# A change to a kernel

A Trainium2 kernel in Tile for eight cores. Each change is traced through the code before it is run; then its result is given, and at the end why.

## The reference

~~~python
import numpy as np
import jax
import jax.numpy as jnp
def _softmax(x, axis=-1):
    return jax.nn.softmax(x, axis=axis)
def _gelu(x):
    return jax.nn.gelu(x, approximate=True)
def _silu(x):
    return jax.nn.silu(x)
def _sigmoid(x):
    return jax.nn.sigmoid(x)
def _layernorm(x, axis=-1, eps=1e-05):
    m = jnp.mean(x, axis=axis, keepdims=True)
    v = jnp.var(x, axis=axis, keepdims=True)
    return (x - m) / jnp.sqrt(v + eps)
def _scatter_add(tgt, idx, src, axis=0):
    return tgt.at[idx].add(src)
def _segment_sum(src, seg, n):
    return jax.ops.segment_sum(src, seg, n)
kernel_name = 'mk_rec_standalone_d1_rec_r8_d2d4fa'
def setup_float32(seed: int=0):
    np.random.seed(seed)
    _w = jnp.asarray
    def _rec_inputs():
        import jax
        import jax.numpy as jnp
        _rk = jax.random.key(0)
        r_x = -0.000292821 + 1.00034 * jax.random.normal(jax.random.fold_in(_rk, 1), (512, 64, 64), jnp.float32)
        return r_x
    r_x = _rec_inputs()
    def _L0_rec_setup():
        import jax, jax.numpy as jnp
        import numpy as np
        B, F, D = (1024, 64, 64)
        key = jax.random.key(0)
        ks = jax.random.split(key, 7)
        return {'x': jax.random.normal(ks[0], (B, F, D), dtype=jnp.float32), 'W1': jax.random.normal(ks[1], (F, F * F), dtype=jnp.float32) * 0.02, 'b1': jax.random.normal(ks[2], (F,), dtype=jnp.float32) * 0.02, 'W2': jax.random.normal(ks[3], (F, F * F), dtype=jnp.float32) * 0.02, 'b2': jax.random.normal(ks[4], (F,), dtype=jnp.float32) * 0.02, 'Wfc': jax.random.normal(ks[5], (1, 2 * F), dtype=jnp.float32) * 0.02, 'bfc': jax.random.normal(ks[6], (1,), dtype=jnp.float32) * 0.02}
    _L0_rec_all = _L0_rec_setup()
    _L0_rec_in = {k: v for k, v in _L0_rec_all.items() if k in ('W1', 'b1', 'W2', 'b2', 'Wfc', 'bfc')}
    del _L0_rec_all
    return {'r_x': r_x, 'L0_rec_W1': _L0_rec_in['W1'], 'L0_rec_b1': _L0_rec_in['b1'], 'L0_rec_W2': _L0_rec_in['W2'], 'L0_rec_b2': _L0_rec_in['b2'], 'L0_rec_Wfc': _L0_rec_in['Wfc'], 'L0_rec_bfc': _L0_rec_in['bfc']}
def reference_float32(r_x, L0_rec_W1, L0_rec_b1, L0_rec_W2, L0_rec_b2, L0_rec_Wfc, L0_rec_bfc):
    import jax
    import jax.numpy as jnp
    def _L0_rec_ref(x, W1, b1, W2, b2, Wfc, bfc):
        import jax, jax.numpy as jnp
        import numpy as np
        B, F, D = (1024, 64, 64)
        b_, f0, d = x.shape
        x0 = x[:, :, None, :]
        h = x
        xs = []
        for W, b in ((W1, b1), (W2, b2)):
            z = (x0 * h[:, None, :, :]).reshape(b_, f0 * f0, d)
            h = jax.nn.relu(jnp.einsum('oc,bcd->bod', W, z) + b[None, :, None])
            xs.append(h)
        pooled = jnp.sum(jnp.concatenate(xs, axis=1), axis=2)
        return pooled @ Wfc.T + bfc
    y = _L0_rec_ref(r_x, L0_rec_W1, L0_rec_b1, L0_rec_W2, L0_rec_b2, L0_rec_Wfc, L0_rec_bfc)
    return y
_drawn_inputs = setup_float32
def setup_float32(seed=0):
    import zlib
    import numpy as np
    out = dict(_drawn_inputs(seed))
    spreads = {}
    factors = {'L0_rec_b2': 4.598}
    for name, (base, spread) in spreads.items():
        noise = np.random.default_rng([zlib.crc32(name.encode()), seed]).standard_normal(out[name].shape)
        drawn = base * np.exp(spread * noise) if base else spread * noise
        out[name] = jnp.asarray(drawn.astype(out[name].dtype))
    for name, factor in factors.items():
        out[name] = (out[name] * factor).astype(out[name].dtype)
    return out
def setup_inputs():
    return {k: jnp.asarray(v).astype(jnp.bfloat16) for k, v in setup_float32(0).items()}
def reference(**inputs):
    out = reference_float32(**{k: v.astype(jnp.float32) for k, v in inputs.items()})
    return jax.tree.map(lambda v: v.astype(jnp.bfloat16), out)
~~~

## The kernel

This version passes the check below.

~~~python
import contextlib
import ml_dtypes
import numpy as np
import concourse.bass as bass
import concourse.tile as tile
from concourse import mybir
BF = mybir.dt.bfloat16
F32 = mybir.dt.float32
AF = mybir.ActivationFunctionType
ALU = mybir.AluOpType
ET = mybir.EngineType
CHUNKS = [(0, 0, 128)] + [(k, 256 * k, 256) for k in range(1, 8)] + [(0, 128, 128)]
NCH = len(CHUNKS)
POOL_TILES = (2, 2, 2, 2)
BATCH_A = ((0, 1), (2, 3))
BATCH_C = ((0, 2), (1, 3))
BATCH_D = ((0, 3), (1, 2))
def input_shard_spec():
    return {"r_x": (("core_a", "core_b", "hbm"), None, None)}
def off_rows(c, cp, a2):
    return [(16 * c + 8 * a2 + r, 16 * cp + q) for q in range(16) for r in range(8)]
def within_rows(grp, part):
    o = 32 * grp
    if part == 0:
        return [(o + 16 * c + u, o + 16 * c + 8 + v) for c in range(2) for u in range(8) for v in range(8)]
    rows = [(o + 16 * c + 8 * h + u, o + 16 * c + 8 * h + 4 + v)
            for h in range(2) for c in range(2) for u in range(4) for v in range(4)]
    rows += [(o + 16 * c + 4 * m + u, o + 16 * c + 4 * m + 2 + v)
             for u in range(2) for c in range(2) for m in range(4) for v in range(2)]
    rows += [(o + 2 * m, o + 2 * m + 1) for m in range(16)]
    return rows + [None] * 16
def tiles():
    ts = [off_rows(*BATCH_A[g], a2) for g in range(2) for a2 in range(2)]
    ts += [within_rows(g, p) for g in range(2) for p in range(2)]
    ts += [off_rows(*BATCH_C[g], a2) for g in range(2) for a2 in range(2)]
    ts += [off_rows(*BATCH_D[g], a2) for g in range(2) for a2 in range(2)]
    return ts
def constants():
    ts = tiles()
    sel4 = np.zeros((4, 32, 4, 128), np.float32)
    sel2 = np.zeros((2, 64, 8, 128), np.float32)
    selt = np.zeros((128, 16, 64), np.float32)
    for t, rows in enumerate(ts):
        for m, pr in enumerate(rows):
            for i in pr or ():
                selt[m, t, i] = -1.0
                if t >= 8:
                    sel2[:, i, t - 8, m] = 1.0
                else:
                    grp, kind = (t // 2) % 2, 2 * (t // 4) + t % 2
                    sel4[grp::2, i - 32 * grp, kind, m] = 1.0
    bf = ml_dtypes.bfloat16
    ident = np.concatenate([np.eye(64), np.eye(64)], 0)
    return (sel4.reshape(128, 4, 128).astype(bf), sel2.reshape(128, 8, 128).astype(bf),
            selt.astype(bf), ident.astype(bf))
def kernel(tc, ins, outs):
    nc = tc.nc
    x, W1, b1, W2, b2, Wfc, bfc = (ins[k] for k in (
        "r_x", "L0_rec_W1", "L0_rec_b1", "L0_rec_W2", "L0_rec_b2", "L0_rec_Wfc", "L0_rec_bfc"))
    out = outs[0]
    sel4_d, sel2_d, selt_d, id_d = (
        nc.inline_tensor(v, name=n) for v, n in zip(constants(), ("sel4_c", "sel2_c", "selt_c", "id_c")))
    with contextlib.ExitStack() as es:
        cp = es.enter_context(tc.sbuf_pool(name="const", bufs=1))
        xp = es.enter_context(tc.sbuf_pool(name="xp", bufs=3))
        hp = es.enter_context(tc.sbuf_pool(name="hp", bufs=3))
        zp = es.enter_context(tc.sbuf_pool(name="zp", bufs=3))
        zsp = es.enter_context(tc.sbuf_pool(name="zsp", bufs=8))
        dp = es.enter_context(tc.tile_pool(name="dp", bufs=1, space=bass.MemoryType.DRAM))
        accp = es.enter_context(tc.psum_pool(name="accp", bufs=1))
        sqp = es.enter_context(tc.psum_pool(name="sqp", bufs=3))
        es.enter_context(tc.manual_schedule(engines={ET.PE, ET.Activation, ET.DVE, ET.Pool, ET.SP}))
        xs = cp.tile([128, 2048], BF, name="xs")
        xh = cp.tile([128, 2, 2, 2048], BF, name="xh")
        sel4 = cp.tile([128, 4, 128], BF, name="sel4")
        sel2 = cp.tile([128, 8, 128], BF, name="sel2")
        selt = cp.tile([128, 16, 64], BF, name="selt")
        ident = cp.tile([128, 64], BF, name="ident")
        wn = cp.tile([128, 4096], BF, name="wn")
        wp1 = cp.tile([64, 16, 128], BF, name="wp1")
        wdg = cp.tile([64, 64], BF, name="wdg")
        wp2 = cp.tile([128, 4096], BF, name="wp2")
        w1t = cp.tile([128, 16, 64], BF, name="w1t")
        w1d = cp.tile([128, 4, 64], BF, name="w1d")
        w2t = cp.tile([128, 32, 64], BF, name="w2t")
        wsq = cp.tile([128, 2, 2, 64], BF, name="wsq")
        bias = cp.tile([128, 2], BF, name="bias")
        wf = cp.tile([64, 2], BF, name="wf")
        wfp = cp.tile([64, 2, 15], BF, name="wfp")
        bfct = cp.tile([8, 1], BF, name="bfct")
        y = cp.tile([8, 8], F32, name="y")
        mine = cp.tile([8, 8], BF, name="mine")
        every = cp.tile([8, 8, 8], BF, name="every")
        hall = [cp.tile([64, 2, 2 * n], BF, name=f"hall{k}") for k, (_, _, n) in enumerate(CHUNKS)]
        scr = [dp.tile([8, 8, 2, n], BF, name=f"scr{k}") for k, (_, _, n) in enumerate(CHUNKS)]
        xv = x[:, :, :].rearrange("(g b) i d -> g i b d", g=2)
        def load_xs(eng, c0, n):
            for g in range(2):
                eng.dma_start(xs[64 * g:64 * g + 64, c0:c0 + n].rearrange("i (b d) -> i b d", d=64),
                              xv[g, :, c0 // 64:(c0 + n) // 64, :])
        def store_scr(k):
            _, c0, n = CHUNKS[k]
            for g in range(2):
                nc.sync.dma_start(scr[k][:, :, g, :].rearrange("r a n -> a r n"), xs[64 * g:64 * g + 64, c0:c0 + n])
        X = [None] * NCH
        H = [None] * NCH
        def load_x(k):
            n = CHUNKS[k][2]
            X[k] = xp.tile([128, 8, 2 * n], BF, name="X")
            src = scr[k][:, :, :, :].rearrange("r a g n -> r (a g n)").unsqueeze(0).to_broadcast([16, 8, 16 * n])
            nc.sync.dma_start(X[k][:].rearrange("p a n -> p (a n)"), src)
        def load_xh(eng, c0, n):
            for b in range(2):
                for g in range(2):
                    p0 = 64 * g + 16 * (b + 2)
                    eng.dma_start(xh[:, b, g, c0:c0 + n], xs[p0:p0 + 16, c0:c0 + n].unsqueeze(1).to_broadcast([16, 8, n]))
        load_xs(nc.sync, 0, 128)
        nc.sync.dma_start(wn[0:64, :], W1[:, :])
        load_xs(nc.sync, 256, 256)
        store_scr(0)
        nc.sync.dma_start(sel2[:], sel2_d[:, :, :])
        load_x(0)
        nc.sync.dma_start(wn[64:128, :], W2[:, :])
        store_scr(1)
        load_xs(nc.sync, 512, 1536)
        load_x(1)
        load_xs(nc.sync, 128, 128)
        nc.gpsimd.dma_start(sel4[:], sel4_d[:, :, :])
        nc.gpsimd.dma_start(ident[:], id_d[:, :])
        nc.gpsimd.dma_start(selt[:], selt_d[:, :, :])
        for g in range(2):
            nc.gpsimd.dma_start(bias[64 * g:64 * g + 64, 0:1], b1[:].unsqueeze(1))
        nc.vector.memset(wp1[:, 4:8, :], 0.0)
        nc.vector.memset(wsq[:], 0.0)
        nc.vector.memset(wfp[:], 0.0)
        def flat(base, dims):
            ap = wn[0:64, 0:1]
            return bass.AP(tensor=ap.tensor, offset=ap.offset + base, ap=[list(ap.ap[0])] + [[s, n] for s, n in dims])
        def padd(eng, t, lo, i0, j0, di, dj, shape):
            n = int(np.prod(shape))
            o_ = wp1[:, t:, :].rearrange("o t m -> o (t m)")[:, lo:lo + n]
            nm = "abc"[:len(shape)]
            o_ = o_.rearrange(f"o ({' '.join(nm)}) -> o {' '.join(nm)}", **dict(zip(nm, shape)))
            d1 = [(64 * i + j, s) for i, j, s in zip(di, dj, shape)]
            d2 = [(64 * j + i, s) for i, j, s in zip(di, dj, shape)]
            eng.tensor_tensor(o_, flat(64 * i0 + j0, d1), flat(64 * j0 + i0, d2), op=ALU.add)
        def sym_off(t0, pairs):
            for n_, (c, cp_) in enumerate(pairs):
                padd(nc.vector, t0 + 2 * n_, 0, 16 * c, 16 * cp_, (8, 0, 1), (0, 1, 0), (2, 16, 8))
        def sym_within(eng):
            for g in range(2):
                o = 32 * g
                padd(eng, 4 + 2 * g, 0, o, o + 8, (16, 1, 0), (16, 0, 1), (2, 8, 8))
                for h in range(2):
                    padd(eng, 5 + 2 * g, 32 * h, o + 8 * h, o + 8 * h + 4, (16, 1, 0), (16, 0, 1), (2, 4, 4))
                for u in range(2):
                    padd(eng, 5 + 2 * g, 64 + 16 * u, o + u, o + 2, (16, 4, 0), (16, 4, 1), (2, 4, 2))
                padd(eng, 5 + 2 * g, 96, o, o + 1, (2,), (2,), (16,))
        def prep_w1(half):
            ps = sqp.tile([128, 2, 512], F32, name="sq")
            psv = ps[:, 0, :].rearrange("p (t o) -> p t o", o=64)
            for t in range(8):
                nc.tensor.matmul(psv[:, t, :], lhsT=wp1[:, 8 * half + t, :], rhs=ident[0:64, :], start=True, stop=True)
            nc.vector.tensor_scalar(w1t[:, 8 * half:8 * half + 8, :], psv, 0.5, None, op0=ALU.mult)
            if half:
                nc.vector.tensor_copy(w1d[:], psv[:, 4:8, :])
        def prep_wsq():
            ps = sqp.tile([128, 2, 512], F32, name="sq")
            for g in range(2):
                for v, ts in enumerate((range(12), range(12, 16))):
                    cps = ps[64 * g:64 * g + 64, g, 64 * v:64 * v + 64]
                    for t in ts:
                        nc.tensor.matmul(cps, lhsT=selt[:, t, :], rhs=w1t[:, t, :], start=(t == ts[0]),
                                         stop=(v == 1 and t == ts[-1]))
                    if v == 0:
                        nc.tensor.matmul(cps, lhsT=wdg[:], rhs=ident[0:64, :], start=False, stop=True)
                nc.vector.tensor_copy(wsq[64 * g:64 * g + 64, :, g, :],
                                      ps[64 * g:64 * g + 64, g, 0:128].rearrange("p (v o) -> p v o", v=2))
        def prep_w2_perm(b):
            v2 = wn[64:128, :].rearrange("o (a r b q) -> o a b q r", r=8, a=8, q=16, b=4)
            nc.vector.tensor_copy(
                wp2[64:128, 1024 * b:1024 * b + 1024].rearrange("o (a q r) -> o a q r", a=8, q=16), v2[:, :, b])
        def prep_w2_t(h, eng):
            ps = sqp.tile([128, 2, 512], F32, name="sq")
            psv = ps[:].rearrange("p g n -> p (g n)").rearrange("p (t o) -> p t o", o=64)
            for t in range(16):
                tt = 16 * h + t
                nc.tensor.matmul(psv[:, t, :], lhsT=wp2[64:128, tt * 128:(tt + 1) * 128], rhs=ident[64:128, :],
                                 start=True, stop=True)
            eng(w2t[:, 16 * h:16 * h + 16, :], psv)
        acc1 = [None] * NCH
        acc2 = [None] * NCH
        PS, ZS, XQ, ZD, Z = {}, {}, {}, {}, {}
        def adds(k, bt):
            _, c0, n = CHUNKS[k]
            PS[k, bt] = [sqp.tile([128, 2, 512], F32, name="sq") for _ in range(2)]
            for t2 in range(2):
                if bt < 2:
                    for g in range(2):
                        for grp in range(2):
                            p0 = 64 * g + 32 * grp
                            nc.tensor.matmul(PS[k, bt][g][:, grp, t2 * n:(t2 + 1) * n],
                                             lhsT=sel4[p0:p0 + 32, 2 * bt + t2, :], rhs=xs[p0:p0 + 32, c0:c0 + n],
                                             start=True, stop=True, tile_position=(p0, 0))
                else:
                    for grp in range(2):
                        for g in range(2):
                            nc.tensor.matmul(PS[k, bt][g][:, grp, t2 * n:(t2 + 1) * n],
                                             lhsT=sel2[64 * g:64 * g + 64, 4 * (bt - 2) + 2 * grp + t2, :],
                                             rhs=xs[64 * g:64 * g + 64, c0:c0 + n], start=True, stop=True)
        def squares(k, bt):
            n = CHUNKS[k][2]
            ZS[k, bt] = [zsp.tile([128, 2, 2 * n], BF, name="zs") for _ in range(2)]
            for g in range(2):
                nc.scalar.activation(ZS[k, bt][g][:], PS[k, bt][g][:, :, 0:2 * n], AF.Square)
        def contr1(k, bt):
            n = CHUNKS[k][2]
            if bt == 0:
                acc1[k] = accp.tile([128, 512], F32, name="acc1")
            for grp in range(2):
                for t2 in range(2):
                    for g in range(2):
                        nc.tensor.matmul(acc1[k][64 * g:64 * g + 64, 0:n], lhsT=w1t[:, 4 * bt + 2 * grp + t2, :],
                                         rhs=ZS[k, bt][g][:, grp, t2 * n:(t2 + 1) * n],
                                         start=(bt == 0 and grp == 0 and t2 == 0), stop=False)
        def xsquare(k):
            _, c0, n = CHUNKS[k]
            XQ[k] = zsp.tile([128, n], BF, name="xq", bufs=3)
            nc.vector.tensor_tensor(XQ[k][:], xs[:, c0:c0 + n], xs[:, c0:c0 + n], op=ALU.mult)
        def contr_sq(k, both, stop):
            n = CHUNKS[k][2]
            vs = (0, 1) if both else (0,)
            for v in vs:
                for g in range(2):
                    nc.tensor.matmul(acc1[k][64 * g:64 * g + 64, 0:n], lhsT=wsq[:, v, g, :], rhs=XQ[k][:],
                                     start=False, stop=(stop and v == vs[-1]))
        def direct(k):
            _, c0, n = CHUNKS[k]
            ZD[k] = zsp.tile([128, 4, 2, n], BF, name="zdir", bufs=2)
            for grp, (c, cp_) in enumerate(BATCH_D):
                nc.vector.tensor_tensor(
                    ZD[k][:, 2 * grp:2 * grp + 2], X[k][:, 2 * c:2 * c + 2].rearrange("p a (g n) -> p a g n", g=2),
                    xh[:, cp_ - 2, :, c0:c0 + n].unsqueeze(1).to_broadcast([128, 2, 2, n]), op=ALU.mult)
        def contr_dir(k):
            n = CHUNKS[k][2]
            for t in range(4):
                for g in range(2):
                    nc.tensor.matmul(acc1[k][64 * g:64 * g + 64, 0:n], lhsT=w1d[:, t, :], rhs=ZD[k][:, t, g, :],
                                     start=False, stop=(t == 3))
        def evac(l, k):
            n = CHUNKS[k][2]
            acc = (acc1, acc2)[l][k]
            for g in range(2):
                nc.scalar.activation(hall[k][:, l, g * n:(g + 1) * n], acc[64 * g:64 * g + 64, 0:n], AF.Relu,
                                     bias=bias[64 * g:64 * g + 64, l:l + 1])
        def load_h(k):
            n = CHUNKS[k][2]
            H[k] = hp.tile([128, 4, 2 * n], BF, name="H")
            for b in range(4):
                nc.sync.dma_start(H[k][:, b, :], hall[k][16 * b:16 * b + 16, 0, :].unsqueeze(1).to_broadcast([16, 8, 2 * n]))
        def products(k, b):
            n = CHUNKS[k][2]
            npl = POOL_TILES[b]
            nd = 8 - npl
            zd = zp.tile([128, 8, 2 * n], BF, name="zd")
            zg = zp.tile([128, 2, 2 * n], BF, name="zg")
            Z[k, b] = (zd, zg)
            h = H[k][:, b, :].unsqueeze(1)
            nc.gpsimd.tensor_tensor(zg[:, 0:npl], X[k][:, nd:8], h.to_broadcast([128, npl, 2 * n]), op=ALU.mult)
            nc.vector.tensor_tensor(zd[:, 0:nd], X[k][:, 0:nd], h.to_broadcast([128, nd, 2 * n]), op=ALU.mult)
        def contr2(k, b):
            n = CHUNKS[k][2]
            nd = 8 - POOL_TILES[b]
            if b == 0:
                acc2[k] = accp.tile([128, 512], F32, name="acc2")
            for a in range(8):
                z = Z[k, b][0][:, a] if a < nd else Z[k, b][1][:, a - nd]
                for g in range(2):
                    nc.tensor.matmul(acc2[k][64 * g:64 * g + 64, 0:n], lhsT=w2t[:, b * 8 + a, :],
                                     rhs=z[:, g * n:(g + 1) * n], start=(b == 0 and a == 0), stop=(b == 3 and a == 7))
        def finish1(k):
            evac(0, k)
            load_h(k)
            if k + 2 < NCH:
                store_scr(k + 2)
                load_x(k + 2)
        sym_off(0, BATCH_A)
        sym_within(nc.gpsimd)
        sym_off(8, BATCH_C)
        sym_off(12, BATCH_D)
        nc.vector.tensor_copy(wdg[:], flat(0, [(65, 64)]))
        adds(0, 0)
        squares(0, 0)
        prep_w1(0)
        adds(0, 1)
        squares(0, 1)
        prep_w1(1)
        adds(0, 2)
        squares(0, 2)
        contr1(0, 0)
        contr1(0, 1)
        xsquare(0)
        adds(0, 3)
        squares(0, 3)
        prep_wsq()
        contr1(0, 2)
        contr1(0, 3)
        contr_sq(0, True, True)
        load_xh(nc.gpsimd, 256, 256)
        for g in range(2):
            nc.gpsimd.dma_start(bias[64 * g:64 * g + 64, 1:2], b2[:].unsqueeze(1))
        for l in range(2):
            nc.gpsimd.dma_start(wf[:, l:l + 1], Wfc[0, 64 * l:64 * l + 64].unsqueeze(1))
        nc.gpsimd.dma_start(bfct[:], bfc[:].unsqueeze(0).to_broadcast([8, 1]))
        finish1(0)
        load_xh(nc.sync, 512, 1536)
        load_xh(nc.sync, 128, 128)
        def l1_item(k, s):
            if s < 3:
                adds(k, s)
                squares(k, s)
                if s == 0:
                    xsquare(k)
            else:
                direct(k)
        def l1_contr(k, s):
            if s < 3:
                contr1(k, s)
                if s == 2:
                    contr_sq(k, False, False)
            else:
                contr_dir(k)
                finish1(k)
        for b in range(4):
            prep_w2_perm(b)
        l1_item(1, 0)
        prep_w2_t(0, nc.vector.tensor_copy)
        l1_item(1, 1)
        l1_contr(1, 0)
        prep_w2_t(1, nc.vector.tensor_copy)
        l1_item(1, 2)
        l1_contr(1, 1)
        l1_item(1, 3)
        l1_contr(1, 2)
        prev1, prev2 = (1, 3), None
        for l in range(2):
            nc.vector.tensor_copy(wfp[:, l, 7:8], wf[:, l:l + 1])
        for k in range(NCH):
            for b in range(4):
                if k + 2 < NCH:
                    l1_item(k + 2, b)
                if prev1:
                    l1_contr(*prev1)
                prev1 = (k + 2, b) if k + 2 < NCH else None
                products(k, b)
                if prev2:
                    contr2(*prev2)
                    if prev2[1] == 3:
                        evac(1, prev2[0])
                prev2 = (k, b)
        contr2(*prev2)
        evac(1, prev2[0])
        pl = sqp.tile([128, 2, 512], F32, name="sq")
        seq = [(0, k) for k in range(1, NCH)] + [(0, 0)] + [(1, k) for k in range(NCH)]
        for n_, (l, k) in enumerate(seq):
            row, c0, n = CHUNKS[k]
            o = pl[0:8, 0, :].rearrange("p (g n) -> p g n", g=2)[:, :, c0 % 256:c0 % 256 + n]
            nc.tensor.matmul(o, lhsT=wfp[:, l, 7 - row:15 - row],
                             rhs=hall[k][:, l, :].rearrange("p (g n) -> p g n", g=2),
                             start=(n_ == 0), stop=(n_ == len(seq) - 1))
        nc.vector.tensor_reduce(y[:], pl[0:8, 0, :].rearrange("p (b d) -> p b d", d=64), axis=mybir.AxisListType.X, op=ALU.add)
        nc.vector.tensor_scalar(mine[:], y[:], bfct[:], None, op0=ALU.add)
        with tc.collective(replica_groups=[list(range(8))], shared_outs=[every[:]], sems=1) as cc:
            (recv,) = cc.sems
            cc.remote_dma_broadcast_einops(every[:], mine[:], remote_sem=recv, repeat="R p f -> S p R f")
            cc.wait_inc(recv, 16, acquire=[every[:]])
        nc.sync.dma_start(out[:, 0].rearrange("(rg k b) -> k rg b", k=8, b=4), every[:].rearrange("k r (g b) -> k (r g) b", g=2))
~~~

## The check

Each version is built for the chip and then run in the instruction-level simulator with its race detector on. The run must end, and the outputs must be finite and agree with the reference within bounds. A version can fail by a data race, a semaphore race, a deadlock, NaN or inf, wrong values, a read of memory that it has not written, or a refusal by the build. The simulator fills memory that was never written with NaN and refuses most reads of bytes that still belong to an earlier tile. Tile gives a tile its slot at its first write; tiles of one tag take their slots in the order in which the code first writes them, while other ready work may be reordered; a deadlock over slots is found when the kernel is built.

## Change 1, to the kernel above

~~~diff
--- before.py
+++ after.py
@@ -9,8 +9,10 @@
 AF = mybir.ActivationFunctionType
 ALU = mybir.AluOpType
 ET = mybir.EngineType
-CHUNKS = [(0, 0, 128)] + [(k, 256 * k, 256) for k in range(1, 8)] + [(0, 128, 128)]
+CHUNKS = [(0, 0, 128), (0, 128, 128)] + [(k, 256 * k, 256) for k in range(1, 7)] + [(7, 1792, 128), (7, 1920, 128)]
 NCH = len(CHUNKS)
+C4 = 512
+DIRECT0 = 2
 POOL_TILES = (2, 2, 2, 2)
 BATCH_A = ((0, 1), (2, 3))
 BATCH_C = ((0, 2), (1, 3))
@@ -62,15 +64,16 @@
         nc.inline_tensor(v, name=n) for v, n in zip(constants(), ("sel4_c", "sel2_c", "selt_c", "id_c")))
     with contextlib.ExitStack() as es:
         cp = es.enter_context(tc.sbuf_pool(name="const", bufs=1))
-        xp = es.enter_context(tc.sbuf_pool(name="xp", bufs=3))
+        xp = es.enter_context(tc.sbuf_pool(name="xp", bufs=4))
         hp = es.enter_context(tc.sbuf_pool(name="hp", bufs=3))
-        zp = es.enter_context(tc.sbuf_pool(name="zp", bufs=3))
+        zp = es.enter_context(tc.sbuf_pool(name="zp", bufs=4))
         zsp = es.enter_context(tc.sbuf_pool(name="zsp", bufs=8))
         dp = es.enter_context(tc.tile_pool(name="dp", bufs=1, space=bass.MemoryType.DRAM))
         accp = es.enter_context(tc.psum_pool(name="accp", bufs=1))
         sqp = es.enter_context(tc.psum_pool(name="sqp", bufs=3))
         es.enter_context(tc.manual_schedule(engines={ET.PE, ET.Activation, ET.DVE, ET.Pool, ET.SP}))
         xs = cp.tile([128, 2048], BF, name="xs")
+        xs2 = cp.tile([128, 2048 - C4], BF, name="xs2")
         xh = cp.tile([128, 2, 2, 2048], BF, name="xh")
         sel4 = cp.tile([128, 4, 128], BF, name="sel4")
         sel2 = cp.tile([128, 8, 128], BF, name="sel2")
@@ -85,13 +88,16 @@
         w2t = cp.tile([128, 32, 64], BF, name="w2t")
         wsq = cp.tile([128, 2, 2, 64], BF, name="wsq")
         bias = cp.tile([128, 2], BF, name="bias")
-        wf = cp.tile([64, 2], BF, name="wf")
-        wfp = cp.tile([64, 2, 15], BF, name="wfp")
+        wf = cp.tile([64, 1], BF, name="wf")
+        wf2 = cp.tile([128, 1], BF, name="wf2")
+        wfp = cp.tile([64, 15], BF, name="wfp")
+        wfp2 = cp.tile([128, 2, 15], BF, name="wfp2")
         bfct = cp.tile([8, 1], BF, name="bfct")
         y = cp.tile([8, 8], F32, name="y")
         mine = cp.tile([8, 8], BF, name="mine")
         every = cp.tile([8, 8, 8], BF, name="every")
-        hall = [cp.tile([64, 2, 2 * n], BF, name=f"hall{k}") for k, (_, _, n) in enumerate(CHUNKS)]
+        h1 = [cp.tile([64, 2 * n], BF, name=f"h1_{k}") for k, (_, _, n) in enumerate(CHUNKS)]
+        h2 = [cp.tile([128, n], BF, name=f"h2_{k}") for k, (_, _, n) in enumerate(CHUNKS)]
         scr = [dp.tile([8, 8, 2, n], BF, name=f"scr{k}") for k, (_, _, n) in enumerate(CHUNKS)]
         xv = x[:, :, :].rearrange("(g b) i d -> g i b d", g=2)
         def load_xs(eng, c0, n):
@@ -114,25 +120,23 @@
                 for g in range(2):
                     p0 = 64 * g + 16 * (b + 2)
                     eng.dma_start(xh[:, b, g, c0:c0 + n], xs[p0:p0 + 16, c0:c0 + n].unsqueeze(1).to_broadcast([16, 8, n]))
+        nc.sync.dma_start(wn[0:64, :], W1[:, :])
         load_xs(nc.sync, 0, 128)
-        nc.sync.dma_start(wn[0:64, :], W1[:, :])
+        load_xs(nc.sync, 128, 128)
+        nc.sync.dma_start(wn[64:128, :], W2[:, :])
+        store_scr(0)
         load_xs(nc.sync, 256, 256)
-        store_scr(0)
-        nc.sync.dma_start(sel2[:], sel2_d[:, :, :])
         load_x(0)
-        nc.sync.dma_start(wn[64:128, :], W2[:, :])
-        store_scr(1)
-        load_xs(nc.sync, 512, 1536)
-        load_x(1)
-        load_xs(nc.sync, 128, 128)
         nc.gpsimd.dma_start(sel4[:], sel4_d[:, :, :])
         nc.gpsimd.dma_start(ident[:], id_d[:, :])
+        nc.gpsimd.dma_start(sel2[:], sel2_d[:, :, :])
         nc.gpsimd.dma_start(selt[:], selt_d[:, :, :])
         for g in range(2):
             nc.gpsimd.dma_start(bias[64 * g:64 * g + 64, 0:1], b1[:].unsqueeze(1))
         nc.vector.memset(wp1[:, 4:8, :], 0.0)
         nc.vector.memset(wsq[:], 0.0)
         nc.vector.memset(wfp[:], 0.0)
+        nc.vector.memset(wfp2[:], 0.0)
         def flat(base, dims):
             ap = wn[0:64, 0:1]
             return bass.AP(tensor=ap.tensor, offset=ap.offset + base, ap=[list(ap.ap[0])] + [[s, n] for s, n in dims])
@@ -144,50 +148,51 @@
             d1 = [(64 * i + j, s) for i, j, s in zip(di, dj, shape)]
             d2 = [(64 * j + i, s) for i, j, s in zip(di, dj, shape)]
             eng.tensor_tensor(o_, flat(64 * i0 + j0, d1), flat(64 * j0 + i0, d2), op=ALU.add)
-        def sym_off(t0, pairs):
+        def sym_off(eng, t0, pairs):
             for n_, (c, cp_) in enumerate(pairs):
-                padd(nc.vector, t0 + 2 * n_, 0, 16 * c, 16 * cp_, (8, 0, 1), (0, 1, 0), (2, 16, 8))
-        def sym_within(eng):
-            for g in range(2):
-                o = 32 * g
-                padd(eng, 4 + 2 * g, 0, o, o + 8, (16, 1, 0), (16, 0, 1), (2, 8, 8))
-                for h in range(2):
-                    padd(eng, 5 + 2 * g, 32 * h, o + 8 * h, o + 8 * h + 4, (16, 1, 0), (16, 0, 1), (2, 4, 4))
-                for u in range(2):
-                    padd(eng, 5 + 2 * g, 64 + 16 * u, o + u, o + 2, (16, 4, 0), (16, 4, 1), (2, 4, 2))
-                padd(eng, 5 + 2 * g, 96, o, o + 1, (2,), (2,), (16,))
+                padd(eng, t0 + 2 * n_, 0, 16 * c, 16 * cp_, (8, 0, 1), (0, 1, 0), (2, 16, 8))
+        def sym_within(eng, g):
+            o = 32 * g
+            padd(eng, 4 + 2 * g, 0, o, o + 8, (16, 1, 0), (16, 0, 1), (2, 8, 8))
+            for h in range(2):
+                padd(eng, 5 + 2 * g, 32 * h, o + 8 * h, o + 8 * h + 4, (16, 1, 0), (16, 0, 1), (2, 4, 4))
+            for u in range(2):
+                padd(eng, 5 + 2 * g, 64 + 16 * u, o + u, o + 2, (16, 4, 0), (16, 4, 1), (2, 4, 2))
+            padd(eng, 5 + 2 * g, 96, o, o + 1, (2,), (2,), (16,))
+        def prep_tile():
+            return accp.tile([128, 512], F32, name="acc2")
         def prep_w1(half):
-            ps = sqp.tile([128, 2, 512], F32, name="sq")
-            psv = ps[:, 0, :].rearrange("p (t o) -> p t o", o=64)
+            ps = prep_tile()
+            psv = ps[:].rearrange("p (t o) -> p t o", o=64)
             for t in range(8):
                 nc.tensor.matmul(psv[:, t, :], lhsT=wp1[:, 8 * half + t, :], rhs=ident[0:64, :], start=True, stop=True)
             nc.vector.tensor_scalar(w1t[:, 8 * half:8 * half + 8, :], psv, 0.5, None, op0=ALU.mult)
             if half:
                 nc.vector.tensor_copy(w1d[:], psv[:, 4:8, :])
         def prep_wsq():
-            ps = sqp.tile([128, 2, 512], F32, name="sq")
+            ps = prep_tile()
+            for v, nt in enumerate((12, 16)):
+                for g in range(2):
+                    cps = ps[64 * g:64 * g + 64, 128 * v + 64 * g:128 * v + 64 * g + 64]
+                    nc.tensor.matmul(cps, lhsT=wdg[:], rhs=ident[0:64, :], start=True, stop=False)
+                    for t in range(nt):
+                        nc.tensor.matmul(cps, lhsT=selt[:, t, :], rhs=w1t[:, t, :], start=False, stop=(t == nt - 1))
             for g in range(2):
-                for v, ts in enumerate((range(12), range(12, 16))):
-                    cps = ps[64 * g:64 * g + 64, g, 64 * v:64 * v + 64]
-                    for t in ts:
-                        nc.tensor.matmul(cps, lhsT=selt[:, t, :], rhs=w1t[:, t, :], start=(t == ts[0]),
-                                         stop=(v == 1 and t == ts[-1]))
-                    if v == 0:
-                        nc.tensor.matmul(cps, lhsT=wdg[:], rhs=ident[0:64, :], start=False, stop=True)
-                nc.vector.tensor_copy(wsq[64 * g:64 * g + 64, :, g, :],
-                                      ps[64 * g:64 * g + 64, g, 0:128].rearrange("p (v o) -> p v o", v=2))
-        def prep_w2_perm(b):
+                nc.vector.tensor_copy(
+                    wsq[64 * g:64 * g + 64, :, g, :],
+                    ps[64 * g:64 * g + 64, 0:256].rearrange("p (v g o) -> p v g o", v=2, g=2)[:, :, g, :])
+        def prep_w2_perm(eng, b):
             v2 = wn[64:128, :].rearrange("o (a r b q) -> o a b q r", r=8, a=8, q=16, b=4)
-            nc.vector.tensor_copy(
+            eng.tensor_copy(
                 wp2[64:128, 1024 * b:1024 * b + 1024].rearrange("o (a q r) -> o a q r", a=8, q=16), v2[:, :, b])
-        def prep_w2_t(h, eng):
-            ps = sqp.tile([128, 2, 512], F32, name="sq")
-            psv = ps[:].rearrange("p g n -> p (g n)").rearrange("p (t o) -> p t o", o=64)
-            for t in range(16):
-                tt = 16 * h + t
-                nc.tensor.matmul(psv[:, t, :], lhsT=wp2[64:128, tt * 128:(tt + 1) * 128], rhs=ident[64:128, :],
+        def prep_w2_t(b):
+            ps = prep_tile()
+            psv = ps[:].rearrange("p (t o) -> p t o", o=64)
+            for a in range(8):
+                tt = 8 * b + a
+                nc.tensor.matmul(psv[:, a, :], lhsT=wp2[64:128, tt * 128:(tt + 1) * 128], rhs=ident[64:128, :],
                                  start=True, stop=True)
-            eng(w2t[:, 16 * h:16 * h + 16, :], psv)
+            nc.vector.tensor_copy(w2t[:, 8 * b:8 * b + 8, :], psv)
         acc1 = [None] * NCH
         acc2 = [None] * NCH
         PS, ZS, XQ, ZD, Z = {}, {}, {}, {}, {}
@@ -195,12 +200,13 @@
             _, c0, n = CHUNKS[k]
             PS[k, bt] = [sqp.tile([128, 2, 512], F32, name="sq") for _ in range(2)]
             for t2 in range(2):
-                if bt < 2:
+                if bt < 2 or (bt == 2 and c0 >= C4):
+                    src = xs[:, c0:c0 + n] if bt < 2 else xs2[:, c0 - C4:c0 - C4 + n]
                     for g in range(2):
                         for grp in range(2):
                             p0 = 64 * g + 32 * grp
                             nc.tensor.matmul(PS[k, bt][g][:, grp, t2 * n:(t2 + 1) * n],
-                                             lhsT=sel4[p0:p0 + 32, 2 * bt + t2, :], rhs=xs[p0:p0 + 32, c0:c0 + n],
+                                             lhsT=sel4[p0:p0 + 32, 2 * (bt % 2) + t2, :], rhs=src[p0:p0 + 32, :],
                                              start=True, stop=True, tile_position=(p0, 0))
                 else:
                     for grp in range(2):
@@ -222,18 +228,18 @@
                     for g in range(2):
                         nc.tensor.matmul(acc1[k][64 * g:64 * g + 64, 0:n], lhsT=w1t[:, 4 * bt + 2 * grp + t2, :],
                                          rhs=ZS[k, bt][g][:, grp, t2 * n:(t2 + 1) * n],
-                                         start=(bt == 0 and grp == 0 and t2 == 0), stop=False)
+                                         start=(bt == 0 and grp == 0 and t2 == 0),
+                                         stop=(bt == 3 and grp == 1 and t2 == 1))
         def xsquare(k):
             _, c0, n = CHUNKS[k]
             XQ[k] = zsp.tile([128, n], BF, name="xq", bufs=3)
             nc.vector.tensor_tensor(XQ[k][:], xs[:, c0:c0 + n], xs[:, c0:c0 + n], op=ALU.mult)
-        def contr_sq(k, both, stop):
-            n = CHUNKS[k][2]
-            vs = (0, 1) if both else (0,)
-            for v in vs:
-                for g in range(2):
-                    nc.tensor.matmul(acc1[k][64 * g:64 * g + 64, 0:n], lhsT=wsq[:, v, g, :], rhs=XQ[k][:],
-                                     start=False, stop=(stop and v == vs[-1]))
+        def contr_sq(k):
+            n = CHUNKS[k][2]
+            v = 0 if k >= DIRECT0 else 1
+            for g in range(2):
+                nc.tensor.matmul(acc1[k][64 * g:64 * g + 64, 0:n], lhsT=wsq[:, v, g, :], rhs=XQ[k][:],
+                                 start=False, stop=False)
         def direct(k):
             _, c0, n = CHUNKS[k]
             ZD[k] = zsp.tile([128, 4, 2, n], BF, name="zdir", bufs=2)
@@ -249,15 +255,17 @@
                                      start=False, stop=(t == 3))
         def evac(l, k):
             n = CHUNKS[k][2]
-            acc = (acc1, acc2)[l][k]
-            for g in range(2):
-                nc.scalar.activation(hall[k][:, l, g * n:(g + 1) * n], acc[64 * g:64 * g + 64, 0:n], AF.Relu,
-                                     bias=bias[64 * g:64 * g + 64, l:l + 1])
+            if l == 0:
+                for g in range(2):
+                    nc.scalar.activation(h1[k][:, g * n:(g + 1) * n], acc1[k][64 * g:64 * g + 64, 0:n], AF.Relu,
+                                         bias=bias[64 * g:64 * g + 64, 0:1])
+            else:
+                nc.scalar.activation(h2[k][:], acc2[k][:, 0:n], AF.Relu, bias=bias[:, 1:2])
         def load_h(k):
             n = CHUNKS[k][2]
             H[k] = hp.tile([128, 4, 2 * n], BF, name="H")
             for b in range(4):
-                nc.sync.dma_start(H[k][:, b, :], hall[k][16 * b:16 * b + 16, 0, :].unsqueeze(1).to_broadcast([16, 8, 2 * n]))
+                nc.sync.dma_start(H[k][:, b, :], h1[k][16 * b:16 * b + 16, :].unsqueeze(1).to_broadcast([16, 8, 2 * n]))
         def products(k, b):
             n = CHUNKS[k][2]
             npl = POOL_TILES[b]
@@ -281,42 +289,12 @@
         def finish1(k):
             evac(0, k)
             load_h(k)
+            if k + 1 < NCH:
+                load_x(k + 1)
             if k + 2 < NCH:
                 store_scr(k + 2)
-                load_x(k + 2)
-        sym_off(0, BATCH_A)
-        sym_within(nc.gpsimd)
-        sym_off(8, BATCH_C)
-        sym_off(12, BATCH_D)
-        nc.vector.tensor_copy(wdg[:], flat(0, [(65, 64)]))
-        adds(0, 0)
-        squares(0, 0)
-        prep_w1(0)
-        adds(0, 1)
-        squares(0, 1)
-        prep_w1(1)
-        adds(0, 2)
-        squares(0, 2)
-        contr1(0, 0)
-        contr1(0, 1)
-        xsquare(0)
-        adds(0, 3)
-        squares(0, 3)
-        prep_wsq()
-        contr1(0, 2)
-        contr1(0, 3)
-        contr_sq(0, True, True)
-        load_xh(nc.gpsimd, 256, 256)
-        for g in range(2):
-            nc.gpsimd.dma_start(bias[64 * g:64 * g + 64, 1:2], b2[:].unsqueeze(1))
-        for l in range(2):
-            nc.gpsimd.dma_start(wf[:, l:l + 1], Wfc[0, 64 * l:64 * l + 64].unsqueeze(1))
-        nc.gpsimd.dma_start(bfct[:], bfc[:].unsqueeze(0).to_broadcast([8, 1]))
-        finish1(0)
-        load_xh(nc.sync, 512, 1536)
-        load_xh(nc.sync, 128, 128)
         def l1_item(k, s):
-            if s < 3:
+            if s < 3 or k < DIRECT0:
                 adds(k, s)
                 squares(k, s)
                 if s == 0:
@@ -324,27 +302,64 @@
             else:
                 direct(k)
         def l1_contr(k, s):
-            if s < 3:
+            if s < 3 or k < DIRECT0:
+                if s == 3:
+                    contr_sq(k)
                 contr1(k, s)
-                if s == 2:
-                    contr_sq(k, False, False)
             else:
+                contr_sq(k)
                 contr_dir(k)
+            if s == 3:
                 finish1(k)
-        for b in range(4):
-            prep_w2_perm(b)
+        POOLED = {}
+        def pool_rows(l, k, first=False, last=False):
+            if first:
+                POOLED[0] = sqp.tile([128, 2, 512], F32, name="sq")
+            row, c0, n = CHUNKS[k]
+            o = POOLED[0][0:8, 0, :].rearrange("p (g n) -> p g n", g=2)[:, :, c0 % 256:c0 % 256 + n]
+            if l == 0:
+                nc.tensor.matmul(o, lhsT=wfp[:, 7 - row:15 - row], rhs=h1[k][:].rearrange("p (g n) -> p g n", g=2),
+                                 start=first, stop=last)
+            else:
+                for g in range(2):
+                    nc.tensor.matmul(o[:, g, :], lhsT=wfp2[:, g, 7 - row:15 - row], rhs=h2[k][:],
+                                     start=first, stop=last and g == 1)
+        sym_off(nc.vector, 0, BATCH_A)
+        sym_within(nc.gpsimd, 0)
+        sym_within(nc.vector, 1)
+        sym_off(nc.gpsimd, 12, BATCH_D)
+        sym_off(nc.vector, 8, BATCH_C)
+        nc.vector.tensor_copy(wdg[:], flat(0, [(65, 64)]))
+        for b in (1, 3):
+            prep_w2_perm(nc.gpsimd, b)
+        l1_item(0, 0)
+        l1_item(0, 1)
+        l1_item(0, 2)
+        prep_w1(0)
+        l1_item(0, 3)
+        prep_w1(1)
+        l1_contr(0, 0)
+        l1_contr(0, 1)
+        prep_wsq()
         l1_item(1, 0)
-        prep_w2_t(0, nc.vector.tensor_copy)
-        l1_item(1, 1)
-        l1_contr(1, 0)
-        prep_w2_t(1, nc.vector.tensor_copy)
-        l1_item(1, 2)
-        l1_contr(1, 1)
-        l1_item(1, 3)
-        l1_contr(1, 2)
+        l1_contr(0, 2)
+        l1_contr(0, 3)
+        for g in range(2):
+            nc.gpsimd.dma_start(bias[64 * g:64 * g + 64, 1:2], b2[:].unsqueeze(1))
+            nc.gpsimd.dma_start(wf2[64 * g:64 * g + 64, :], Wfc[0, 64:128].unsqueeze(1))
+        nc.gpsimd.dma_start(wf[:], Wfc[0, 0:64].unsqueeze(1))
+        nc.gpsimd.dma_start(bfct[:], bfc[:].unsqueeze(0).to_broadcast([8, 1]))
+        store_scr(1)
+        for b in (0, 2):
+            prep_w2_perm(nc.vector, b)
+        for s in range(1, 4):
+            prep_w2_t(s - 1)
+            l1_item(1, s)
+            l1_contr(1, s - 1)
+            if s == 1:
+                load_xh(nc.sync, 256, 256)
+        prep_w2_t(3)
         prev1, prev2 = (1, 3), None
-        for l in range(2):
-            nc.vector.tensor_copy(wfp[:, l, 7:8], wf[:, l:l + 1])
         for k in range(NCH):
             for b in range(4):
                 if k + 2 < NCH:
@@ -353,21 +368,36 @@
                     l1_contr(*prev1)
                 prev1 = (k + 2, b) if k + 2 < NCH else None
                 products(k, b)
+                if k == 0 and b == 0:
+                    load_xs(nc.sync, 512, 1536)
+                if k == 0 and b == 1:
+                    for g in range(2):
+                        for n_, c in enumerate((0, 2, 1, 3)):
+                            p0 = 64 * g + 16 * n_
+                            nc.sync.dma_start(xs2[p0:p0 + 16, :].rearrange("i (b d) -> i b d", d=64),
+                                              xv[g, 16 * c:16 * c + 16, C4 // 64:32, :])
+                if k == 0 and b == 3:
+                    load_xh(nc.sync, 512, 1536)
+                    nc.vector.tensor_copy(wfp[:, 7:8], wf[:])
+                    for g in range(2):
+                        nc.vector.tensor_copy(wfp2[64 * g:64 * g + 64, g, 7:8], wf2[64 * g:64 * g + 64, :])
                 if prev2:
                     contr2(*prev2)
                     if prev2[1] == 3:
                         evac(1, prev2[0])
+                if k == NCH - 2:
+                    for n_ in range(3 * b, min(3 * b + 3, NCH)):
+                        pool_rows(0, (n_ + 2) % NCH, first=(n_ == 0))
+                if k == NCH - 1:
+                    for n_ in range(3 * b, min(3 * b + 3, NCH - 2)):
+                        pool_rows(1, n_)
+                    if b == 2:
+                        pool_rows(1, NCH - 2)
                 prev2 = (k, b)
         contr2(*prev2)
         evac(1, prev2[0])
-        pl = sqp.tile([128, 2, 512], F32, name="sq")
-        seq = [(0, k) for k in range(1, NCH)] + [(0, 0)] + [(1, k) for k in range(NCH)]
-        for n_, (l, k) in enumerate(seq):
-            row, c0, n = CHUNKS[k]
-            o = pl[0:8, 0, :].rearrange("p (g n) -> p g n", g=2)[:, :, c0 % 256:c0 % 256 + n]
-            nc.tensor.matmul(o, lhsT=wfp[:, l, 7 - row:15 - row],
-                             rhs=hall[k][:, l, :].rearrange("p (g n) -> p g n", g=2),
-                             start=(n_ == 0), stop=(n_ == len(seq) - 1))
+        pool_rows(1, NCH - 1, last=True)
+        pl = POOLED[0]
         nc.vector.tensor_reduce(y[:], pl[0:8, 0, :].rearrange("p (b d) -> p b d", d=64), axis=mybir.AxisListType.X, op=ALU.add)
         nc.vector.tensor_scalar(mine[:], y[:], bfct[:], None, op0=ALU.add)
         with tc.collective(replica_groups=[list(range(8))], shared_outs=[every[:]], sems=1) as cc:
~~~

### Trace

1. Diff, in order.
- CHUNKS becomes ten: 0 and 1 cover columns 0:128 and 128:256, indices 2..7 are 256 wide from column 256 on, 8 and 9 are 128 wide. C4 = 512, DIRECT0 = 2 are new.
- xp and zp go from 3 to 4 buffers; xs2 is new; hall splits into h1 (64 partitions) and h2 (128 partitions); wf/wfp split into wf, wf2, wfp, wfp2.
- The prologue loads only xs columns 0:512; `store_scr(1)`, `load_xs(nc.sync, 512, 1536)` and `load_x(1)` leave it.
- sym and perm helpers take an engine; prep tiles move from tag sq to tag acc2; prep_w2_t now handles 8 tiles, one bank.
- prep_wsq is rebuilt: variant 1 holds everything.
- adds uses xs2 with sel4 for bt 2 from chunk 3 on.
- contr_sq picks one variant; evac(1) is a single activation.
- finish1(k): `load_x(k + 1)` first, then `store_scr(k + 2)`.
- The opening sequence is rewritten; `store_scr(1)` comes late; `load_xs(nc.sync, 512, 1536)`, xs2 and xh loads go into the k = 0 trips; pooling moves into the loop.

2. SBUF space, bytes per partition. Constants, among them xs 4096, xs2 3072, xh 16384, wn 8192, wp2 8192, come to about 56 KB. h1 adds 8192 and h2 4096. X is 4 × 8192, H 3 × 4096, zd 4 × 8192, zg 4 × 2048, zs 8 × 2048, xq 3 × 512, zdir 2 × 4096. The sum is near 181,000. The Trainium skill's SBUF page gives about 208 KiB usable, so there is room. PSUM: acc1 one bank, acc2 one, sq three times two: eight.

3. Does the xs2 permutation match sel4? xs2 position blocks hold x chunks in the order 0, 2, 1, 3. Selector group 0, kinds 0 and 1, is off_rows(0, 1, a2): rows 8·a2 + r and 16 + q of the group. In xs2 these are x rows 8·a2 + r and 32 + q, which is off_rows(0, 2, a2). Group 1 gives chunks 1 and 3. BATCH_C is ((0,2),(1,3)), so w1t tiles 8..11 fit.

4. prep_wsq accumulation. For g = 0 the v = 0 group writes partitions 0:64, columns 0:64, and finishes before v = 1 starts at columns 128:192 of the same bank and quadrants. The second start clears bits there, not data, as the skill's PSUM page states, and no open group is left to suffer. The g = 1 groups sit in other quadrants. The evacuation view `"p (v g o) -> p v g o"` takes exactly 128·v + 64·g. Variant 1 is now wdg plus 16 tiles, right for chunks 0 and 1, which square all four batches.

5. Each scr tile: who writes it, and when is it read? Writers are only `store_scr(k)`. In the prologue `store_scr(0)` precedes `load_x(0)`, so chunk 0 is sound. Chunk 1 follows by running the opening sequence: l1_item(0, 0..3), l1_contr(0,0), l1_contr(0,1), prep_wsq, l1_item(1,0), l1_contr(0,2), `l1_contr(0, 3)`. The last has s == 3, so `finish1(0)` runs: evac(0,0), load_h(0), then

   `if k + 1 < NCH: load_x(k + 1)`

   which is load_x(1), a DMA from `scr[1]` into X[1]. Then `store_scr(2)`.

   `store_scr(1)` is written only afterwards, below the bias, wf2, wf and bfct loads. The old prologue line that filled scr[1] early was removed by the diff. So load_x(1) is issued with no earlier writer of scr[1].

6. Could the dependency tracking turn that round? Dependencies come from access history in trace order: a read traced before a write makes the later write wait for the read, not the reverse. SP's instructions are under `manual_schedule` as well. Even a reordering scheduler would have to keep the write after the read. scr[1] has one buffer, its own name and no other writer, so load_x(1) fetches 8·8·2·128 elements that nothing has written. X[1] is consumed by `products(1, b)`, both on Pool and DVE, hence by contr2 for chunk 1. The bytes matter.

7. Is there a second case? `finish1(1)` runs from `l1_contr(*prev1)` with prev1 = (1, 3), on trip k = 0, b = 0. It issues load_x(2), whose scr[2] was stored by finish1(0) from xs[:, 256:512], loaded in the prologue: sound. It then issues `store_scr(3)`, with CHUNKS[3] = (2, 512, 256), reading xs[:, 512:768]. The loader of these columns is `load_xs(nc.sync, 512, 1536)` under `if k == 0 and b == 0`, which stands after `products(k, b)` in the same trip, while l1_contr stands before products. The prologue covers 0:128, 128:256 and 256:512 only. So this store too reads columns that nothing has written, and load_x(3) would carry them on. From finish1(2) at k = 1, b = 0 onward, store_scr(4) reads loaded columns: the middle trips are sound.

8. Other first reads. adds(3, 2) reads xs2 at k = 1, loaded at k = 0, b = 1. direct(3) reads xh at 512:768 at k = 1, b = 3; its load is at k = 0, b = 3. direct(2) reads xh 256:512 at k = 0, b = 3, loaded in the opening. wfp and wfp2 are filled at k = 0, b = 3, long before pooling at k = 8. These close by the order of the code.

9. Slots. Prep tiles on tag acc2 are each evacuated on DVE before the next is written, and prep_w2_t(3) precedes contr2(0, 0). The POOLED sq tile appears at k = 8, when k + 2 < 10 no longer holds and no adds remain. No cycle shows. Its first matmul is chunk 2, 2 × 256 = 512 columns with start, so every later accumulation finds set bits.

10. pool_rows(1, 8) at k = 9, b = 2 reads h2[8], evacuated at k = 9, b = 0 when prev2 is (8, 3). pool_rows(1, 9) follows the last evac. Both closed. The Pool tensor copies in prep_w2_perm are SBUF to SBUF, legal there.

11. Weighing. Two reads of unwritten bytes occur on every schedule: scr[1] by load_x(1) in finish1(0), met first, and xs[:, 512:768] by store_scr(3) in finish1(1). NaN in X[1] would be a consequence if the simulator lets the bytes through, and the build could also object to a tile read before its first write, but the root is the unwritten read. The forecast is a failure at the DMA load of scr[1].

Verdict before the run: it reads memory that it has not written, or goes out of bounds (chance of passing: 3 in 100).

### Result

The version produced NaN or inf.

~~~text
concourse.bass_interp.WorkerFailure: Worker process crashed during simulation: 1 (exit code 1), 2 (exit code 1), 3 (exit code 1), 4 (exit code 1), 5 (exit code 1), 6 (exit code 1), 7 (exit code 1), 8 (exit code 1)
Worker 1 raised bass_rust.NonfiniteError: scr1_164 has 262144 nan elements, 100%
(The other workers' errors are in this exception's `raised`, and on stderr.)
~~~

## Trying a fix

Step 5 found it: `scr1_164` is `scr[1]`, read by `load_x(1)` before `store_scr(1)`; its 16,384 elements broadcast sixteenfold make 262144, 100% NaN. Step 7's `store_scr(3)` slip is mended too: `load_xs(nc.sync, 512, 1536)` must precede `finish1(1)`.

~~~diff
--- before.py
+++ after.py
@@ -128,4 +128,5 @@
         load_xs(nc.sync, 256, 256)
         load_x(0)
+        store_scr(1)
         nc.gpsimd.dma_start(sel4[:], sel4_d[:, :, :])
         nc.gpsimd.dma_start(ident[:], id_d[:, :])
@@ -350,5 +351,5 @@
         nc.gpsimd.dma_start(wf[:], Wfc[0, 0:64].unsqueeze(1))
         nc.gpsimd.dma_start(bfct[:], bfc[:].unsqueeze(0).to_broadcast([8, 1]))
-        store_scr(1)
+        load_xs(nc.sync, 512, 1536)
         for b in (0, 2):
             prep_w2_perm(nc.vector, b)
@@ -369,6 +370,4 @@
                 prev1 = (k + 2, b) if k + 2 < NCH else None
                 products(k, b)
-                if k == 0 and b == 0:
-                    load_xs(nc.sync, 512, 1536)
                 if k == 0 and b == 1:
                     for g in range(2):
~~~

`store_scr(1)` now follows the load of columns 128:256 and precedes `load_x(1)`; the 1536-column load precedes `store_scr(3)`. The moves add no tile, so SBUF and PSUM totals stay the same, and neither moved DMA waits on later work. Step 8's other first reads keep their order. What remains is a fault in the pooling that the NaN hid, a modest risk. Chance of passing: 88 in 100.

The patched version passed the check.

The run confirms that the two moves together pass; it was not run on a chip, and neither move was tested alone. The patch cures the faults: each value now arrives before its read. It gives up part of the re-timing, as chunk 1's store returns to the prologue and the 1536-column load leaves the first trip. `store_scr(1)` could also stand later, directly before `l1_contr(0, 3)`.

## Why change 1 failed

The rule is from the code and the check: a DRAM tile read before its first write holds the simulator's NaN, and a write that stands later in the code waits for the read instead of feeding it. The same holds for columns of `xs` that a store copies out: their load must stand before the store.

In the old kernel the prologue held `store_scr(1)` before `load_x(1)`, and `load_xs(nc.sync, 512, 1536)` before any store of those columns.

On a chip the load would take whatever DRAM held, and `products(1, b)` multiplies it into chunk 1's second layer, so the code itself shows real harm.

The trace in hindsight. The forecast was right about the place and the cause, though the verdict named an unwritten read and the run was recorded as NaN or inf. Step 5 decided it. Step 1 is loose in one point: `load_xh(nc.sync, 256, 256)` stands ahead of the loop and not in a k = 0 trip, as step 8 has it. The result bears out step 6: the load was not turned round behind the store. It also settles step 11's doubt: the build did not object; the simulator did.

Step 7 named a second fault, in `finish1(1)`. The first run stopped earlier, so no run showed this one. The patched version lacks it, because the load now stands ahead of the loop, where `store_scr(1)` had been.

To carry over. When a change re-times loads so that a finish step fetches the next chunk, check, by running the opening calls and the first trips of the loop in order, that each scratch tile's store precedes its first fetch, and that the load feeding a store precedes that store.
